# A change to a kernel

A Trainium2 kernel in Tile. Each change is traced through the code before it is run; then its result is given, and at the end why.

## The kernel

This version passes the check below. Parts that the changes do not touch are left out, as marked.

~~~python
import struct
from contextlib import ExitStack
import concourse.bass as bass
import concourse.tile as tile
from concourse import mybir
from concourse.bass import ds
from concourse.masks import make_identity
from concourse._compat import with_exitstack
F32 = mybir.dt.float32
BF16 = mybir.dt.bfloat16
I32 = mybir.dt.int32
U16 = mybir.dt.uint16
# ... lines 13 to 15 left out
PSUM = bass.MemoryType.PSUM
# ... lines 17 to 20 left out
P = 128
# ... lines 22 to 25 left out
def common_path(
# ... lines 27 to 39 left out
    bd: bass.AP,
    out: bass.AP,
    odd: bass.AP,
):
    nc = tc.nc
    N, C = x.shape
# ... lines 46 to 49 left out
    HID = W1.shape[1]
    NX = Wg.shape[1]
    KC = C // P
    KH = HID // P
    EPS = 1e-5
    SLOPE = 0.2
    NB = -(-N // P)
# ... lines 57 to 60 left out
    ND, NC, WIN = 14, 4, 40
    NR = WIN - ND
    NS = NC * P
    T = ND + NC
# ... lines 65 to 76 stand in the diff
    dram = ctx.enter_context(tc.tile_pool(name="scratch", bufs=1, space=DRAM))
    dram4 = ctx.enter_context(tc.tile_pool(name="scratch4", bufs=4, space=DRAM))
    table = dram.tile([N, TW], F32, name="table")
    keys = dram.tile([NWIN, WIN], I32, name="keys")
    by_expert = dram.tile([SPARE + P, RW], F32, name="by_expert")
    ident = const.tile([P, P], F32, name="ident")
    make_identity(nc, ident)
    iota_s = const.tile([P, NS], F32, name="iota_s")
# ... lines 85 to 87 left out
    iota_p = const.tile([P, 1], F32, name="iota_p")
    nc.gpsimd.iota(iota_p, pattern=[[0, 1]], base=0, channel_multiplier=1,
                   allow_small_or_imprecise_dtypes=True)
    slot_of = const.tile([P, NC], F32, name="slot_of")
    nc.gpsimd.iota(slot_of, pattern=[[P, NC]], base=0, channel_multiplier=1,
                   allow_small_or_imprecise_dtypes=True)
    before = const.tile([P, P], F32, name="before")
    nc.vector.tensor_scalar(before, iota_r, iota_p, None, op0=ALU.is_gt)
    ones = const.tile([P, P], F32, name="ones")
    nc.vector.memset(ones, 1.0)
# ... lines 98 to 103 stand in the diff
    blank = const.tile([P, RW], F32, name="blank")
    nc.gpsimd.memset(blank, 0.0)
    nc.gpsimd.memset(blank[:, RW - 1:], float(N))
    first_f = const.tile([P, NB + 1], F32, name="first_f")
    nc.gpsimd.iota(first_f[:, 0:1], pattern=[[0, 1]], base=0, channel_multiplier=KS,
                   allow_small_or_imprecise_dtypes=True)
    first = const.tile([P, NB + 1], I32, name="first")
    nc.gpsimd.iota(first[:, 0:1], pattern=[[0, 1]], base=0, channel_multiplier=KS)
    cnt = const.tile([P, NB], F32, name="cnt")
    late = const.tile([P, NB, 2], F32, name="late")
    bad = const.tile([P, 3], F32, name="bad")
    src_term = const.tile([P, NB, 2 * H, 3], BF16, name="src_term")
    def rows_of(b):
        return min(P, N - b * P)
    def rsqrt(pool, o, var, name):
        n = list(var.shape)
        ve = pool.tile(n, F32, name=name + "ve")
        nc.vector.tensor_scalar(ve, var, EPS, None, op0=ALU.add)
        gi = pool.tile(n, I32, name=name + "gi")
        nc.vector.tensor_single_scalar(gi, ve.bitcast(I32), 1, op=ALU.logical_shift_right)
        nc.vector.tensor_scalar(gi, gi, -1.0, float(0x5F375A00), op0=ALU.mult, op1=ALU.add)
        g = gi.bitcast(F32)
        sq = pool.tile(n, F32, name=name + "sq")
        for it in range(3):
            nc.vector.tensor_mul(sq, g, g)
            nc.vector.scalar_tensor_tensor(sq, sq, -0.5, ve, op0=ALU.mult, op1=ALU.mult)
            nc.vector.scalar_tensor_tensor(o if it == 2 else g, sq, 1.5, g, op0=ALU.add, op1=ALU.mult)
    def thirds(o, v, pool, name):
        piece = pool.tile([3, v.shape[-1]], BF16, name=name, bufs=1)
        for i in range(3):
# ... lines 134 to 136 left out
            else:
                nc.vector.scalar_tensor_tensor(o, piece, ident[:3, i:i + 1], o, op0=ALU.mult, op1=ALU.add)
            if i < 2:
                nc.vector.tensor_sub(v, v, piece)
    with ExitStack() as edges:
        edges.enter_context(tc.manual_schedule())
        plan = []
# ... lines 144 to 150 stand in the diff
        pfix = edges.enter_context(tc.tile_pool(name="pfix", bufs=1, space=PSUM))
        ps2 = edges.enter_context(tc.tile_pool(name="eps2", bufs=2, space=PSUM))
        pff = edges.enter_context(tc.tile_pool(name="pff", bufs=3, space=PSUM))
        fix = pfix.tile([P, 512], F32, name="fix")
# ... lines 155 to 157 left out
        sp = pre.enter_context(tc.tile_pool(name="sort", bufs=1))
        wp = pre.enter_context(tc.tile_pool(name="projw", bufs=3))
        gpool = pre.enter_context(tc.tile_pool(name="projg", bufs=3))
# ... lines 161 to 163 left out
        def load_edges(name, v, fill):
            t = sp.tile([P, ES], I32, name=name)
# ... lines 166 to 170 left out
        if E > E0 * P:
            with nc.allow_non_contiguous_dma(reason="under 128 edges"):
# ... lines 173 to 175 left out
        w_sb = sp.tile([P, KC, TW], F32, name="w_sb")
        nc.scalar.dma_start(out=w_sb[:, :, :HC], in_=W.rearrange("(k p) c -> p k c", p=P))
        a_bc = sp.tile([P, 2 * D], F32, name="a_bc")
        nc.scalar.dma_start(out=a_bc, in_=a.partition_broadcast(P))
        bias = sp.tile([P, TW], F32, name="bias")
        nc.scalar.dma_start(out=bias[:, :HC], in_=Wb.partition_broadcast(P))
# ... lines 182 to 185 left out
        filler = sp.tile([P, KS - ES], I32, name="filler")
# ... lines 187 to 192 left out
        def exchange(v, o, d, flip):
# ... lines 194 to 209 left out
            elif r:
# ... lines 211 to 225 left out
        bufs = [key0.bitcast(F32)] + [keyb if i % 2 == 0 else keya for i in range(len(steps))]
# ... lines 227 to 229 left out
        def keep_keys():
            nc.sync.dma_start(out=by_row[:, :ES], in_=bufs[-1].bitcast(I32))
        bias3 = sp.tile([3, TW], BF16, name="bias3")
        sq = sp.tile([P, KC, H], F32, name="sq")
        top = sp.tile([P, H], F32, name="top")
        junk2 = sp.tile([P, D], F32, name="junk2")
        def columns(k):
            v = bias if k == KC else w_sb[:, k, :]
# ... lines 238 to 303 left out
        def n_xn(b):
            xn = node["xn", b] = wp.tile([P, C], F32, name="xn", bufs=4)
            nc.scalar.activation(xn, chunk("xg", b), AF.Identity, bias=nm[:, b:b + 1], scale=rs[:, b:b + 1])
        def n_turn(b):
            pT = node["pT", b] = ps2.tile([P, 512], F32, name="pm")
            xn = node.pop(("xn", b))
            for k in range(KC):
                nc.tensor.transpose(pT[:, k * P:(k + 1) * P], xn[:, k * P:(k + 1) * P], ident)
        def n_turned(b):
            xT = node["xT", b] = wp.tile([P, KC * P], F32, name="xT")
            nc.scalar.copy(xT, node.pop(("pT", b))[:, :KC * P])
        def n_project(b):
            pW = node["pW", b] = pff.tile([P, 512], F32, name="pf")
            xT = node.pop(("xT", b))
            nc.tensor.matmul(pW[:, :TW], ones_bf[:3, :], bias3, start=True, stop=False)
            for k in range(KC):
                nc.tensor.matmul(pW[:, :TW], xT[:, k * P:(k + 1) * P], w_sb[:, k, :],
                                 start=False, stop=(k == KC - 1))
        def n_row(b):
            if b % CH == 0:
                node["tb", b] = gpool.tile([P, CH, TW], F32, name="tb")
            nc.scalar.copy(chunk("tb", b), node.pop(("pW", b))[:, :TW])
        def n_store(b0):
            n = min(NB, b0 + CH) - b0
            tb = node["tb", b0][:, :n]
            nc.scalar.copy(z_all[:, b0:b0 + n, :], tb[:, :, HC + H:])
# ... lines 330 to 348 left out
        for k in range(KC):
            early(0.1, columns, k)
        early(0.2, bound)
        early(0.3, columns, KC)
# ... lines 353 to 356 left out
        for i, (d, flip) in enumerate(steps):
# ... lines 358 to 367 left out
        for j, b in enumerate(range(n4, NB - 1)):
# ... lines 369 to 394 left out
        def weights():
            pre.close()
            wts = edges.enter_context(tc.tile_pool(name="wts", bufs=1))
            wt["w1"] = wts.tile([P, KC, HID], F32, name="w1_sb")
            nc.sync.dma_start(out=wt["w1"], in_=W1.rearrange("(k p) f -> p k f", p=P))
            wt["b1"] = wts.tile([P, KH], F32, name="b1_sb")
            wt["wg"] = wts.tile([P, KH, G], F32, name="wg_sb")
            nc.vector.memset(wt["wg"], 0.0)
            with nc.allow_non_contiguous_dma(reason="small loads"):
                nc.sync.dma_start(out=wt["b1"], in_=b1.rearrange("(j p) -> p j", p=P))
                nc.sync.dma_start(out=wt["wg"][:, :, :NX], in_=Wg.rearrange("(j p) e -> p j e", p=P))
            wt["bg"] = wts.tile([P, NX], F32, name="bg_bc")
            nc.sync.dma_start(out=wt["bg"], in_=bg.partition_broadcast(P))
            wt["wd"] = wts.tile([P, NX * KH * C], F32, name="wd_sb")
            wt["fold"] = wts.tile([P, NX], F32, name="fold")
            nc.vector.memset(wt["fold"], 0.0)
            for g in range(4):
                nc.vector.tensor_add(wt["fold"], wt["fold"], ident[:, g * G:g * G + NX])
        def expert_weights(e):
# ... lines 414 to 422 stand in the diff
        at(3, 81, lambda: thirds(bd3, wt["v"], fw, "bd_p"))
        for e in range(NX):
            at(3 + e, 80, expert_weights, e)
        win, kept, rows, own, sums, res = {}, {}, {}, {}, {}, {}
        def window(b):
            win[b] = kp.tile([P, WIN], I32, name="win")
# ... lines 429 to 432 left out
        def measure(b):
            w = win[b].bitcast(F32)
            mine = kp.tile([P, WIN], F32, name="mine")
            mark = int(0x40000000 + ((b + 1) << 20))
            nc.vector.tensor_scalar(mine, w, of_bits(mark), None, op0=ALU.is_lt, op1=ALU.add,
# ... lines 438 to 452 stand in the diff
            nc.vector.tensor_copy(late[:, b, :], p_o)
            base = late[:, b, 0:1]
            stop = kp.tile([P, 1], F32, name="stop")
            nc.vector.tensor_add(stop, base, over)
            rest_i = kp.tile([P, NR], I32, name="rest_i")
            nc.vector.tensor_single_scalar(rest_i, w[:, ND:], 0xFFFFF, op=ALU.bitwise_and)
            rest = kp.tile([P, NR + 1], F32, name="rest")
            nc.vector.tensor_scalar(rest[:, :NR], rest_i, 8192.0, None, op0=ALU.add)
            nc.vector.tensor_copy(rest[:, NR:], base)
            pick = kp.tile([P, NS], F32, name="pick")
            nc.vector.tensor_scalar(pick, iota_s, base, None, op0=ALU.is_ge)
            nc.vector.scalar_tensor_tensor(pick, iota_s, stop, pick, op0=ALU.is_lt, op1=ALU.mult)
            top_i = kp.tile([P, ND], I32, name="top_i")
            nc.vector.tensor_single_scalar(top_i, w[:, :ND], 13, op=ALU.logical_shift_right)
            loc = kp.tile([P, T], F32, name="loc", bufs=5)
            nc.vector.tensor_scalar(loc[:, :ND], top_i, float(0x20000 + b * P), None, op0=ALU.subtract)
            kept[b].update(loc=loc, rest=rest, pick=pick)
        def judge():
            nc.vector.tensor_scalar(cnt, cnt, float(WIN - 1), None, op0=ALU.is_gt, op1=ALU.max,
                                    accum_out=bad[:, 0:1])
            nc.vector.tensor_scalar(cnt, late[:, :, 1], float(NS), None, op0=ALU.is_gt, op1=ALU.max,
                                    accum_out=bad[:, 1:2])
            p_bad = fix[:1, 488:491]
# ... lines 476 to 481 stand in the diff
            k["pm"] = ps2.tile([P, 512], F32, name="pm")
            pk = k["pm"][:, :NC * (NR + 1)].rearrange("p (c r) -> p c r", c=NC)
            for c in range(NC):
                nc.tensor.matmul(pk[:, c, :], k["pick"][:, c * P:(c + 1) * P], k["rest"], start=True, stop=True)
        def choose(b):
            k = kept[b]
            loc, dsti = k["loc"], k["dsti"]
            pk = k["pm"][:, :NC * (NR + 1)].rearrange("p (c r) -> p c r", c=NC)
            col = kp.tile([P, NC], F32, name="col")
            nc.vector.tensor_sub(col, slot_of, pk[:, :, NR])
            hit = kp.tile([P, NC, NR], F32, name="hit")
# ... lines 493 to 495 left out
            got = kp.tile([P, NC], F32, name="got")
            nc.vector.tensor_reduce(got, hit, AX.X, ALU.add)
            got_i = kp.tile([P, NC], I32, name="got_i")
# ... lines 499 to 501 left out
            nc.vector.tensor_scalar(loc[:, ND:], got_i, -1.0, None, op0=ALU.add)
        def spread(b):
            k = kept[b]
            pl = k.pop("pm")[:T, 512 - P:]
            nc.tensor.transpose(pl, k["loc"], ident)
            lT = kp.tile([T, P], BF16, name="lT")
            nc.scalar.copy(lT, pl)
            lrow = dram4.tile([T, P], BF16, name="lrow")
            nc.sync.dma_start(out=lrow, in_=lT)
            k["lbc"] = kp.tile([P, T * P], BF16, name="lbc")
            nc.sync.dma_start(out=k["lbc"], in_=lrow.rearrange("t p -> (t p)").partition_broadcast(P))
        def compare(b):
            lbc = kept[b]["lbc"]
            nc.vector.tensor_scalar(lbc, lbc, iota_p, None, op0=ALU.is_equal)
        def factors(b):
            k = kept[b]
            k["ps"] = ps2.tile([P, 512], F32, name="pm")
            p_s = k["ps"][:, :T * 2 * H * 3].rearrange("p (t c) -> p t c", t=T)
            lbc = k.pop("lbc")
# ... lines 521 to 523 left out
        def factor_sums(b):
            k = kept[b]
            k["fs"] = ep.tile([P, T, 2 * H], F32, name="fs")
            p_s = k.pop("ps")[:, :T * 2 * H * 3].rearrange("p (t a i) -> p t a i", t=T, i=3)
            nc.vector.tensor_reduce(k["fs"], p_s, AX.X, ALU.add)
        def fetch(b, q):
            wg = gp.tile([P, HT, TW], F32, name="wg")
            seen["latest"] = "wg"
            for t in range(HT):
                nc.gpsimd.indirect_dma_start(
                    out=wg[:, t, :], out_offset=None, in_=table[:, :],
                    in_offset=bass.IndirectOffsetOnAxis(ap=kept[b]["dsti"][:, q * HT + t:q * HT + t + 1], axis=0))
            rows[b, q] = [wg]
# ... lines 537 to 541 left out
        def compare_back(b, q):
            hot = ep.tile([P, HT, P], F32, name="hot", bufs=3)
            nc.vector.tensor_tensor(hot, iota_ps.unsqueeze(1).to_broadcast([P, HT, P]),
                                    kept[b]["loc"][:, q * HT:(q + 1) * HT].unsqueeze(2).to_broadcast([P, HT, P]),
                                    op=ALU.is_equal)
            rows[b, q].append(hot)
        def weigh(b, q):
            wg = rows[b, q][0]
# ... lines 550 to 553 left out
            nc.vector.tensor_mul(fe, kept[b]["fs"][:, ts, :], wg[:, :, HC:])
            nc.vector.tensor_max(p_w, fe[:, :, :H], fe[:, :, H:])
            nc.scalar.copy(wg[:, :, HC:HC + H], p_w)
            wgv = wg[:, :, :HC].rearrange("p t (h d) -> p t h d", d=D)
            nc.vector.tensor_mul(wgv, wgv, p_w.unsqueeze(3).to_broadcast([P, HT, H, D]))
        def add_up(b, q):
            wg, hot = rows.pop((b, q))
            if q == 0:
                sums[b] = ps2.tile([P, HC + H], F32, name="p_a")
            for t in range(HT):
                nc.tensor.matmul(sums[b], hot[:, t, :], wg[:, t, :HC + H],
                                 start=(q == 0 and t == 0), stop=(q * HT + t == T - 1))
# ... lines 566 to 576 stand in the diff
            xo, wo = own[b][:r, 0, :], own.pop(b)[:r, 1, :]
            p_a = sums.pop(b)
            lone = ep.tile([P, 1], F32, name="lone")
            nc.vector.tensor_scalar(lone[:r], p_a[:r, HC:HC + 1], 0.0, None, op0=ALU.is_equal)
            den = ep.tile([P, H], F32, name="den")
            nc.vector.tensor_scalar(den[:r], p_a[:r, HC:], lone[:r], None, op0=ALU.add)
            nc.vector.reciprocal(den[:r], den[:r])
            nc.vector.scalar_tensor_tensor(xo, wo, lone[:r], xo, op0=ALU.mult, op1=ALU.add)
            for h in range(H):
                hs = slice(h * D, (h + 1) * D)
                nc.vector.scalar_tensor_tensor(o[:, hs], p_a[:r, hs], den[:r, h:h + 1], xo[:, hs],
                                               op0=ALU.mult, op1=ALU.add)
# ... lines 589 to 591 left out
        order = fc.tile([P, NX], F32, name="order")
        nc.gpsimd.iota(order, pattern=[[-1, NX]], base=NX, channel_multiplier=0,
                       allow_small_or_imprecise_dtypes=True)
        heads = fc.tile([P, NX], F32, name="heads")
        nc.gpsimd.iota(heads, pattern=[[CAP, NX]], base=0, channel_multiplier=0,
                       allow_small_or_imprecise_dtypes=True)
        count = fc.tile([P, NX], F32, name="count")
        nc.vector.tensor_copy(count, heads)
        done = fc.tile([1, NX], F32, name="done")
# ... lines 601 to 606 stand in the diff
            tc.add_to_no_dep_group(group, ins)
            seen[group] = 1
        def apart(group):
# ... lines 610 to 617 stand in the diff
            pT = pff.tile([P, 512], F32, name="pf")
            for k in range(KC):
                for i, xn in enumerate(xns):
# ... lines 621 to 631 stand in the diff
                for k in range(KC):
                    nc.tensor.matmul(ph[:, :w], wt["w1"][:, k, j * P:(j + 1) * P], xT[:, k, :w],
# ... lines 634 to 640 stand in the diff
            rr, mom = res[k]["rows"], res[k].pop("mom")
            rsqrt(fw, rr[:, :nb, C + 1], mom[:, :nb, 1], "n2")
            nc.vector.scalar_tensor_tensor(rr[:, :nb, C], mom[:, :nb, 0], -1.0, rr[:, :nb, C + 1],
                                           op0=ALU.mult, op1=ALU.mult)
            nc.vector.tensor_copy(rr[:, :nb, C + 3], token[:, bs[0]:bs[0] + nb])
# ... lines 646 to 687 stand in the diff
            lg = res[k]["lg"][:, :nb]
            mx = res[k]["mx"] = fw.tile([P, FB], F32, name="mx")
            nc.vector.tensor_reduce(mx[:, :nb], lg, AX.X, ALU.max)
            nc.vector.tensor_sub(lg, lg, mx[:, :nb].unsqueeze(2).to_broadcast([P, nb, NX]))
        def g_exp(k):
            lg = res[k]["lg"][:, :len(blocks_of(k))]
            nc.scalar.activation(lg, lg, AF.Exp)
        def g_choose(k):
            bs = blocks_of(k)
            nb = len(bs)
            lg, mx = res[k].pop("lg")[:, :nb], res[k].pop("mx")[:, :nb]
            mxb = mx.unsqueeze(2).to_broadcast([P, nb, NX])
            sx = fw.tile([P, FB], F32, name="sx")[:, :nb]
            nc.vector.tensor_reduce(sx, lg, AX.X, ALU.add)
            nc.vector.reciprocal(sx, sx)
            nc.vector.tensor_mul(lg, lg, sx.unsqueeze(2).to_broadcast([P, nb, NX]))
            nc.vector.tensor_reduce(mx, lg, AX.X, ALU.max)
            nc.vector.tensor_copy(res[k]["rows"][:, :nb, C + 2], mx)
            ordb = order.unsqueeze(1).to_broadcast([P, nb, NX])
            nc.vector.tensor_tensor(lg, lg, mxb, op=ALU.is_equal)
            nc.vector.tensor_mul(lg, lg, ordb)
            nc.vector.tensor_reduce(mx, lg, AX.X, ALU.max)
            oh = res[k]["oh"] = fw.tile([P, FB, NX], F32, name="oh")
            r = rows_of(bs[-1])
# ... lines 712 to 716 left out
        def g_count(k):
            nb = len(blocks_of(k))
            ohf = res[k]["oh"][:, :nb].rearrange("p b e -> p (b e)")
            pr = res[k]["pr"] = pff.tile([P, 512], F32, name="pf")
            nc.tensor.matmul(pr[:, :nb * NX], before, ohf, start=True, stop=True)
            nc.tensor.matmul(pr[:, 64:64 + nb * NX], ones, ohf, start=True, stop=True)
        def g_place(k):
            nb = len(blocks_of(k))
            oh, pr = res[k].pop("oh"), res[k].pop("pr")
            p_bef = pr[:, :nb * NX].rearrange("p (b e) -> p b e", e=NX)
            p_tot = pr[:, 64:64 + nb * NX].rearrange("p (b e) -> p b e", e=NX)
            at = fw.tile([P, FB + 1, NX], F32, name="at")
# ... lines 729 to 734 left out
            place = fw.tile([P, FB], F32, name="place")
            nc.vector.tensor_reduce(place[:, :nb], at[:, :nb], AX.X, ALU.add)
            place_i = res[k]["place"] = fw.tile([P, FB], I32, name="place_i")
            nc.vector.tensor_copy(place_i[:, :nb], place[:, :nb])
        def g_send(k):
            place_i, rr = res[k].pop("place"), res[k].pop("rows")
            for i, b in enumerate(blocks_of(k)):
                r = rows_of(b)
                apart("rows")
# ... lines 744 to 746 left out
                distinct(st.ins, "rows")
        def pad_lists():
            end_i = fw.tile([1, NX], I32, name="end_i")
            nc.vector.tensor_copy(end_i, count[:1])
            for e in range(NX):
                _, eo = nc.values_load_multi_w_load_instructions(
                    end_i[:, e:e + 1], engines=[SP], min_val=0, max_val=SPARE - P,
                    skip_runtime_bounds_check_because="a list holds N rows at most")
                st = nc.sync.dma_start(out=by_expert[ds(eo[0], P), :], in_=blank)
                distinct(st.ins, "rows")
        def tabulate(k, n, last):
            if last:
                pad_lists()
            full_i = fw.tile([1, NX], I32, name="full_i")
            nc.vector.tensor_scalar(full_i, count[:1], float(P - 1 if last else 0), None, op0=ALU.add)
            nc.vector.tensor_single_scalar(full_i, full_i, 7, op=ALU.logical_shift_right)
            upto = fw.tile([1, NX + 1], F32, name="upto")
            nc.vector.memset(upto[:, :1], 0.0)
            avail = fw.tile([1, NX], F32, name="avail")
# ... lines 766 to 771 stand in the diff
            nc.vector.tensor_add(done, shift, upto[:, 1:])
            past = fw.tile([1, NMAX, NX + 1], F32, name="past")[:, :n]
            nc.vector.tensor_tensor(past, upto.unsqueeze(1).to_broadcast([1, n, NX + 1]),
                                    iota_s[:1, :n].unsqueeze(2).to_broadcast([1, n, NX + 1]), op=ALU.is_le)
            tab_f = fw.tile([1, 2, NMAX], F32, name="tab_f")[:, :, :n]
            nc.vector.tensor_reduce(tab_f[:, 0, :], past[:, :, 1:], AX.X, ALU.add)
            pickd = fw.tile([1, NMAX, NX], F32, name="pickd")[:, :n]
            nc.vector.tensor_sub(pickd, past[:, :, :NX], past[:, :, 1:])
# ... lines 780 to 786 stand in the diff
                nc.vector.tensor_add(tab_f[:, 1, :], tab_f[:, 1, :], spare)
                nc.vector.tensor_scalar(tab_f[:, 0, :], tab_f[:, 0, :], float(NX - 1), None, op0=ALU.min)
            who = res[k]["who"] = fw.tile([1, NMAX, 2], I32, name="who")
            nc.vector.tensor_scalar(who[:, :n, 0], tab_f[:, 0, :], float(KH * C), None, op0=ALU.mult)
            nc.vector.tensor_scalar(who[:, :n, 1], tab_f[:, 0, :], float(C), None, op0=ALU.mult)
            where = res[k]["where"] = fw.tile([1, NMAX], I32, name="where")
            nc.vector.tensor_scalar(where[:, :n], tab_f[:, 1, :], float(P), None, op0=ALU.mult)
        def w_load(k, t0, nt):
# ... lines 795 to 817 stand in the diff
                who[0:1, t0 + i, 0:1], engines=[PE], min_val=0, max_val=(NX - 1) * KH * C,
                skip_runtime_bounds_check_because=reason)
            _, bo = nc.values_load_multi_w_load_instructions(
                who[0:1, t0 + i, 1:2], engines=[PE], min_val=0, max_val=(NX - 1) * C,
                skip_runtime_bounds_check_because=reason)
            py = res[k]["py", t0, i] = pff.tile([P, 512], F32, name="pf")
            nc.tensor.matmul(py[:, :C], ones_bf[:3, :], bd3[:, ds(bo[0], C)], start=True, stop=False)
            for j in range(KH):
                nc.tensor.matmul(py[:, :C], hT[:, j, i * P:(i + 1) * P],
                                 wt["wd"][:, ds(wo[0] + j * C, C)], start=False, stop=(j == KH - 1))
# ... lines 828 to 834 stand in the diff
                                           op0=ALU.mult, op1=ALU.add)
        def w_send(k, t0, i):
            apart("out")
            st = nc.gpsimd.indirect_dma_start(
                out=out[:, :], out_offset=bass.IndirectOffsetOnAxis(ap=res[k]["idx", t0][:, i:i + 1], axis=0),
                in_=res[k].pop(("y", t0, i)), in_offset=None, bounds_check=N - 1, oob_is_err=False)
            distinct(st.ins, "out")
        for b in range(NB):
# ... lines 843 to 853 left out
            at(u + 3, 62, owned, b)
            for q in range(3):
                at(u + q, 30, fetch, b, q)
                at(u + q + 1, 48, compare_back, b, q)
# ... lines 858 to 915 stand in the diff
def gat_then_ffn_kernel(
    ctx: ExitStack,
    tc: tile.TileContext,
    x: bass.AP,
# ... lines 920 to 929 left out
    bd: bass.AP,
    out: bass.AP,
):
    keep = ctx.enter_context(tc.tile_pool(name="keep", bufs=1))
    odd = keep.tile([1, 1], I32, name="odd")
    common_path(tc, x, src, dst, W, Wb, a, W1, b1, Wg, bg, Wd, bd, out, odd)
    flag = tc.nc.values_load(odd[0:1, 0:1], min_val=0, max_val=1,
                             skip_runtime_bounds_check_because="a flag, 0 or 1")
    with tc.If(flag > 0):
        general_path(tc, x, src, dst, W, Wb, a, W1, b1, Wg, bg, Wd, bd, out)
@with_exitstack
def general_path(
# ... lines 942 to 954 left out
    bd: bass.AP,
    out: bass.AP,
):
    nc = tc.nc
    N, C = x.shape
# ... lines 960 to 963 left out
    HID = W1.shape[1]
    NX = Wg.shape[1]
    KC = C // P
    KH = HID // P
    EPS = 1e-5
    SLOPE = 0.2
    NB = -(-N // P)
    NBP = NB + 1
    EC = -(-E // P)
    G = 4
# ... lines 974 to 980 left out
    const = ctx.enter_context(tc.tile_pool(name="g_const", bufs=1))
    dram = ctx.enter_context(tc.tile_pool(name="g_scratch", bufs=1, space=DRAM))
    table = dram.tile([N, TW], F32, name="table")
    slots = dram.tile([P * NT, 2], I32, name="slots")
    ident = const.tile([P, P], F32, name="ident")
    make_identity(nc, ident)
    iota_r = const.tile([P, P], F32, name="iota_r")
    nc.gpsimd.iota(iota_r, pattern=[[1, P]], base=0, channel_multiplier=0,
                   allow_small_or_imprecise_dtypes=True)
    iota_p = const.tile([P, 1], F32, name="iota_p")
    nc.gpsimd.iota(iota_p, pattern=[[0, 1]], base=0, channel_multiplier=1,
                   allow_small_or_imprecise_dtypes=True)
    eps_t = const.tile([P, 1], F32, name="eps_t")
    nc.vector.memset(eps_t, EPS)
    nbig = const.tile([P, 1], F32, name="nbig")
    nc.vector.memset(nbig, -BIG)
    acc = const.tile([P, NBP * AW], F32, name="acc")
    accv = acc.rearrange("p (b h d) -> p b h d", h=H, d=DA)
    state = const.tile([P, NBP * SW], F32, name="state")
    statev = state.rearrange("p (b s) -> p b s", s=SW)
    norm2 = const.tile([P, NB, 2], F32, name="norm2")
    loc = const.tile([P, NT], F32, name="loc")
    rec = const.tile([P, NT, 2], I32, name="rec")
    tile_blk = const.tile([1, NT], I32, name="tile_blk")
# ... lines 1005 to 1018 left out
    with ExitStack() as sort:
        sp = sort.enter_context(tc.tile_pool(name="g_sort", bufs=1))
# ... lines 1021 to 1044 left out
        before = sp.tile([P, P], F32, name="before")
        nc.vector.tensor_scalar(before, iota_r, iota_p, None, op0=ALU.is_gt)
        upto = sp.tile([P, P], F32, name="upto")
        nc.vector.tensor_scalar(upto, iota_r, iota_p, None, op0=ALU.is_ge)
        ones = sp.tile([P, P], F32, name="ones")
# ... lines 1050 to 1069 left out
        nc.tensor.matmul(p_all, ones, row, start=True, stop=True)
        p_pre = sps.tile([P, NBP], F32, name="p_pre")
        nc.tensor.matmul(p_pre, before, row, start=True, stop=True)
        nt_all = tiles_of(p_all, P, "nt_all")
        last = sp.tile([P, NBP], F32, name="last")
        nc.vector.tensor_tensor_scan(last, nt_all, nt_all, 0.0, op0=ALU.add, op1=ALU.max)
# ... lines 1076 to 1093 left out
        for t0 in range(0, NT, 512):
# ... lines 1095 to 1126 left out
        wp = sort.enter_context(tc.tile_pool(name="g_projw", bufs=3))
        pps = sort.enter_context(tc.tile_pool(name="g_projps", bufs=2, space=PSUM))
# ... lines 1129 to 1134 left out
        for b in range(NB):
# ... lines 1136 to 1139 left out
            xn = wp.tile([P, C], F32, name="xn")
            nc.vector.tensor_scalar(xn[:r], xt[:r], mv[:r, 0:1], rs[:r], op0=ALU.subtract, op1=ALU.mult)
            pT = pps.tile([P, KC, P], F32, name="pT")
            for k in range(KC):
                nc.tensor.transpose(pT[:, k, :r], xn[:r, k * P:(k + 1) * P], ident[:r, :r])
            xT = wp.tile([P, KC, P], F32, name="xT")
# ... lines 1146 to 1166 left out
    wts = ctx.enter_context(tc.tile_pool(name="g_wts", bufs=1))
# ... lines 1168 to 1181 left out
    with ExitStack() as edges:
        gp = edges.enter_context(tc.tile_pool(name="g_gath", bufs=3))
# ... lines 1184 to 1188 left out
        def scores(t0):
# ... lines 1190 to 1209 left out
            _, blk_of = nc.values_load_multi_w_load_instructions(
# ... lines 1211 to 1259 left out
        for t0 in range(G, NT + G, G):
# ... lines 1261 to 1287 left out
    with ExitStack() as ffn:
        fc = ffn.enter_context(tc.tile_pool(name="g_ffnc", bufs=1))
        fw = ffn.enter_context(tc.tile_pool(name="g_ffnw", bufs=2))
        fo = ffn.enter_context(tc.tile_pool(name="g_ffno", bufs=3))
        q1 = ffn.enter_context(tc.tile_pool(name="g_fps1", bufs=1, space=PSUM))
# ... lines 1293 to 1296 left out
        for b0 in range(0, NB, 4):
            bs = range(b0, min(NB, b0 + 4))
            rows = [rows_of(b) for b in bs]
            ntok = sum(rows)
            xT = fw.tile([P, KC, 4 * P], F32, name="xT2")
            xns = []
            for b, r in zip(bs, rows):
                xn = fo.tile([P, C], F32, name="xn2", bufs=6)
# ... lines 1305 to 1309 left out
            for k in range(KC):
                pT = q1.tile([P, 4 * P], F32, name="pT2")
# ... lines 1312 to 1314 left out
            hT = fw.tile([P, KH, 4 * P], F32, name="hT")
# ... lines 1316 to 1322 left out
            pl = q1.tile([P, 4, NX], F32, name="pl")
            lg = fw.tile([P, 4, NX], F32, name="lg")
# ... lines 1325 to 1362 left out
                    py = q2.tile([P, 2, C], F32, name="py")
# ... lines 1364 to 1393 left out
~~~

## The check

Each version is built for the chip and then run in the instruction-level simulator with its race detector on. The run must end, and the outputs must be finite and agree with the reference within bounds. A version can fail by a data race, a semaphore race, a deadlock, NaN or inf, wrong values, a read of memory that it has not written, or a refusal by the build. The simulator fills memory that was never written with NaN and refuses most reads of bytes that still belong to an earlier tile. Tile gives a tile its slot at its first write; tiles of one tag take their slots in the order in which the code first writes them, while other ready work may be reordered; a deadlock over slots is found when the kernel is built.

## Change 1, to the kernel above

~~~diff
--- before.py
+++ after.py
@@ -65,12 +65,14 @@
     HT = T // 3
     TW = HC + 2 * H
     FB = 4
-    NPH = -(-NB // FB)
+    NPH = -(-(NB - 1) // FB) + 1
     G = P // 4
     RW = C + 4
     CAP = (-(-N // P) + 1) * P
     SPARE = NX * CAP
     NMAX = 2 * NX
+    TILES = (N + NX * (P - 1)) // P - 1
+    LAG = NX * P // 2
     SPREAD = 60.0
     NWIN = -(-P * KS // WIN)
     const = ctx.enter_context(tc.tile_pool(name="const", bufs=1))
@@ -98,6 +100,8 @@
     token = const.tile([P, NB], F32, name="token")
     nc.gpsimd.iota(token, pattern=[[P, NB]], base=0, channel_multiplier=1,
                    allow_small_or_imprecise_dtypes=True)
+    before_bf = const.tile([P, P], BF16, name="before_bf")
+    nc.vector.tensor_copy(before_bf, before)
     ones_bf = const.tile([P, P], BF16, name="ones_bf")
     nc.gpsimd.memset(ones_bf, 1.0)
     bd3 = const.tile([3, NX * C], BF16, name="bd3")
@@ -144,7 +148,7 @@
         def at(slot, place, fn, *args):
             plan.append((slot, place, len(plan), fn, args))
         kp = edges.enter_context(tc.tile_pool(name="keyp", bufs=2))
-        gp = edges.enter_context(tc.tile_pool(name="gath", bufs=6))
+        gp = edges.enter_context(tc.tile_pool(name="gath", bufs=5))
         ep = edges.enter_context(tc.tile_pool(name="edge", bufs=2))
         fc = edges.enter_context(tc.tile_pool(name="ffnc", bufs=1))
         fw = edges.enter_context(tc.tile_pool(name="ffnw", bufs=2))
@@ -414,9 +418,8 @@
             wdv = wt["wd"].rearrange("p (e j c) -> p e j c", e=NX, c=C)
             nc.sync.dma_start(out=wdv[:, e], in_=Wd[e].rearrange("(j p) c -> p j c", p=P))
         def expert_bias():
-            v = fw.tile([P, KH, 2 * P], F32, name="hT").rearrange("p j t -> p (j t)")[:3, :NX * C]
-            nc.sync.dma_start(out=v, in_=bd.rearrange("e c -> (e c)").partition_broadcast(3))
-            wt["v"] = v
+            wt["v"] = hT.rearrange("p j t -> p (j t)")[:3, :NX * C]
+            nc.sync.dma_start(out=wt["v"], in_=bd.rearrange("e c -> (e c)").partition_broadcast(3))
         wt = {}
         at(1, 80, weights)
         at(1, 81, expert_bias)
@@ -438,15 +441,15 @@
                                     accum_out=cnt[:, b:b + 1])
             nc.vector.tensor_add(first_f[:, b + 1:b + 2], first_f[:, b:b + 1], cnt[:, b:b + 1])
             nc.vector.tensor_copy(first[:, b + 1:b + 2], first_f[:, b + 1:b + 2])
-            over = kp.tile([P, 1], F32, name="over")
+            over = kp.tile([P, 1], BF16, name="over")
             nc.vector.tensor_scalar(over, cnt[:, b:b + 1], float(-ND), 0.0, op0=ALU.add, op1=ALU.max)
             dsti = kp.tile([P, T], I32, name="dsti", bufs=5)
             nc.vector.tensor_single_scalar(dsti[:, :ND], win[b][:, :ND], 0x1FFF, op=ALU.bitwise_and)
             kept[b] = {"over": over, "dsti": dsti}
         def prefix(b):
             p_o = kept[b]["po"] = fix[:, 480 + 2 * (b % 4):482 + 2 * (b % 4)]
-            nc.tensor.matmul(p_o[:, 0:1], before, kept[b]["over"], start=True, stop=True)
-            nc.tensor.matmul(p_o[:, 1:2], ones, kept[b]["over"], start=True, stop=True)
+            nc.tensor.matmul(p_o[:, 0:1], before_bf, kept[b]["over"], start=True, stop=True)
+            nc.tensor.matmul(p_o[:, 1:2], ones_bf, kept[b]["over"], start=True, stop=True)
         def split(b):
             w = win.pop(b)
             over, p_o = kept[b]["over"], kept[b]["po"]
@@ -476,6 +479,7 @@
             nc.tensor.matmul(p_bad, ones[:, :1], bad, start=True, stop=True)
             odd_f = fc.tile([1, 1], F32, name="odd_f")
             nc.vector.tensor_reduce(odd_f, p_bad, AX.X, ALU.max)
+            nc.vector.tensor_tensor(odd_f, odd_f, over, op=ALU.max)
             nc.vector.tensor_scalar(odd, odd_f, 0.0, None, op0=ALU.is_gt)
         def gather_late(b):
             k = kept[b]
@@ -566,11 +570,12 @@
         def finish(b):
             kept.pop(b)
             r = rows_of(b)
-            k, i = b // FB, b % FB
+            k = -(-b // FB)
+            i = b - blocks_of(k)[0]
             if i == 0:
                 res[k] = {"rows": fw.tile([P, FB, RW], F32, name="res"),
                           "mom": fw.tile([P, FB, 2], F32, name="mom")}
-                if N < (k + 1) * FB * P:
+                if blocks_of(k)[-1] == NB - 1 and N % P:
                     nc.vector.memset(res[k]["rows"], 0.0)
                     nc.vector.memset(res[k]["mom"], 0.0)
             o = res[k]["rows"][:r, i, :]
@@ -601,6 +606,7 @@
         nc.vector.tensor_scalar(done, heads[:1], 1.0 / P, None, op0=ALU.mult)
         seen = {}
         idle = fc.tile([1, 1], F32, name="idle")
+        over = fc.tile([1, 1], F32, name="over")
         def distinct(ins, group):
             if group in seen:
                 tc.declare_no_dep(ins, group=group, reason="places are distinct")
@@ -610,8 +616,9 @@
             if seen.get("latest") == group:
                 nc.gpsimd.memset(idle, 0.0)
             seen["latest"] = group
-        def normed(v, name):
-            xn = fw.tile([P, C], F32, name=name)
+        hT = fc.tile([P, KH, FB * P], F32, name="hT")
+        def normed(v):
+            xn = fw.tile([P, C], F32, name="xnf", bufs=4)
             nc.scalar.activation(xn, v[:, :C], AF.Identity, bias=v[:, C:C + 1], scale=v[:, C + 1:C + 2])
             return xn
         def turn(xns):
@@ -621,11 +628,10 @@
                     nc.tensor.transpose(pT[:, (k * len(xns) + i) * P:(k * len(xns) + i + 1) * P],
                                         xn[:, k * P:(k + 1) * P], ident)
             return pT
-        def turned(pT, n):
-            xT = fw.tile([P, KC, 2 * P], F32, name="xT")
-            nc.scalar.copy(xT[:, :, :n * P], pT[:, :KC * n * P].rearrange("p (k t) -> p k t", k=KC))
-            return xT
-        def hidden(xT, hT, n, js):
+        def turned(xT, pT, i, n):
+            nc.scalar.copy(xT[:, :, 2 * i * P:(2 * i + n) * P],
+                           pT[:, :KC * n * P].rearrange("p (k t) -> p k t", k=KC))
+        def hidden(xT, n, js):
             w = n * P
             for j in js:
                 ph = pff.tile([P, 512], F32, name="pf")
@@ -634,7 +640,7 @@
                                      start=(k == 0), stop=(k == KC - 1))
                 nc.scalar.activation(hT[:, j, :w], ph[:, :w], AF.Gelu, bias=wt["b1"][:, j:j + 1])
         def blocks_of(k):
-            return range(k * FB, min(NB, (k + 1) * FB))
+            return range(max(0, (k - 1) * FB + 1), min(NB, k * FB + 1))
         def g_norm(k):
             bs = blocks_of(k)
             nb = len(bs)
@@ -646,42 +652,36 @@
         def pair_of(k, i):
             return range(2 * i, min(2 * i + 2, len(blocks_of(k))))
         def g_xn(k, i):
-            res[k]["xn", i] = [normed(res[k]["rows"][:, j, :], "xng") for j in pair_of(k, i)]
+            res[k]["xn", i] = [normed(res[k]["rows"][:, j, :]) for j in pair_of(k, i)]
         def g_turn(k, i):
             res[k]["pT", i] = turn(res[k].pop(("xn", i)))
         def g_turned(k, i):
-            res[k]["xT", i] = turned(res[k].pop(("pT", i)), len(pair_of(k, i)))
-        def g_hidden(k, i, part):
-            if part == 0:
-                res[k]["hT", i] = fw.tile([P, KH, 2 * P], F32, name="hT")
-            xT = res[k]["xT", i] if part == 0 else res[k].pop(("xT", i))
-            hidden(xT, res[k]["hT", i], len(pair_of(k, i)), range(part * KH // 2, (part + 1) * KH // 2))
-        def g_logits(k, i):
-            w = len(pair_of(k, i)) * P
-            hT = res[k].pop(("hT", i))
-            plg = pff.tile([P, 512], F32, name="pf")
+            if i == 0:
+                res[k]["xT"] = fw.tile([P, KC, FB * P], F32, name="xT")
+            turned(res[k]["xT"], res[k].pop(("pT", i)), i, len(pair_of(k, i)))
+        def g_hidden(k, part):
+            hidden(res[k]["xT"], len(blocks_of(k)), range(part * KH // 4, (part + 1) * KH // 4))
+        def g_logits(k):
+            w = len(blocks_of(k)) * P
+            plg = res[k]["plg"] = pff.tile([P, 512], F32, name="pf")
             for j in range(KH):
                 g = j % 4
                 nc.tensor.matmul(plg[g * G:(g + 1) * G, :w], wt["wg"][:, j, :], hT[:, j, :w],
                                  start=(j < 4), stop=(j >= KH - 4), tile_position=(0, g * G))
-            res[k]["plg", i] = plg
-        def g_logits_out(k, i):
-            w = len(pair_of(k, i)) * P
-            lgT = fw.tile([P, 2 * P], F32, name="lgT")
-            nc.scalar.copy(lgT[:, :w], res[k].pop(("plg", i))[:, :w])
-            res[k]["lgT", i] = lgT
-        def g_fold(k, i):
-            lgT = res[k].pop(("lgT", i))
-            pl = pff.tile([P, 512], F32, name="pf")
-            for n, _ in enumerate(pair_of(k, i)):
+        def g_logits_out(k):
+            w = len(blocks_of(k)) * P
+            lgT = res[k]["lgT"] = fw.tile([P, FB * P], F32, name="lgT", bufs=1)
+            nc.scalar.copy(lgT[:, :w], res[k].pop("plg")[:, :w])
+        def g_fold(k):
+            lgT = res[k].pop("lgT")
+            pl = res[k]["pl"] = pff.tile([P, 512], F32, name="pf")
+            for n, _ in enumerate(blocks_of(k)):
                 nc.tensor.matmul(pl[:, n * NX:(n + 1) * NX], lgT[:, n * P:(n + 1) * P], wt["fold"], start=True, stop=True)
-            res[k]["pl", i] = pl
-        def g_bias(k, i):
-            n = len(pair_of(k, i))
-            if i == 0:
-                res[k]["lg"] = fw.tile([P, FB, NX], F32, name="lg")
-            nc.vector.tensor_add(res[k]["lg"][:, 2 * i:2 * i + n],
-                                 res[k].pop(("pl", i))[:, :n * NX].rearrange("p (b e) -> p b e", e=NX),
+        def g_bias(k):
+            n = len(blocks_of(k))
+            res[k]["lg"] = fw.tile([P, FB, NX], F32, name="lg")
+            nc.vector.tensor_add(res[k]["lg"][:, :n],
+                                 res[k].pop("pl")[:, :n * NX].rearrange("p (b e) -> p b e", e=NX),
                                  wt["bg"].unsqueeze(1).to_broadcast([P, n, NX]))
         def g_max(k):
             nb = len(blocks_of(k))
@@ -766,6 +766,8 @@
             nc.vector.tensor_copy(avail, full_i)
             nc.vector.tensor_sub(avail, avail, done)
             nc.vector.tensor_tensor_scan(upto[:, 1:], avail, avail, 0.0, op0=ALU.add, op1=ALU.max)
+            if last:
+                nc.vector.tensor_scalar(over, upto[:, NX:], float(-n), None, op0=ALU.add)
             nc.vector.tensor_scalar(upto[:, 1:], upto[:, 1:], float(n), None, op0=ALU.min)
             shift = fw.tile([1, NX], F32, name="shift")
             nc.vector.tensor_sub(shift, done, upto[:, :NX])
@@ -780,7 +782,7 @@
             nc.vector.tensor_mul(pickd, pickd, shift.unsqueeze(1).to_broadcast([1, n, NX]))
             nc.vector.tensor_reduce(tab_f[:, 1, :], pickd, AX.X, ALU.add)
             nc.vector.tensor_add(tab_f[:, 1, :], tab_f[:, 1, :], iota_s[:1, :n])
-            if last:
+            if n:
                 spare = fw.tile([1, NMAX], F32, name="spare")[:, :n]
                 nc.vector.tensor_scalar(spare, tab_f[:, 1, :], -1.0, float(SPARE // P), op0=ALU.mult, op1=ALU.add)
                 nc.vector.tensor_mul(spare, spare, past[:, :, NX])
@@ -795,23 +797,21 @@
             _, ro = nc.values_load_multi_w_load_instructions(
                 res[k]["where"][0:1, t0:t0 + nt], engines=[SP], min_val=0, max_val=SPARE,
                 skip_runtime_bounds_check_because="a tile of a list, or the spare tile")
-            sr = res[k]["sr", t0] = fw.tile([P, 2, RW], F32, name="sr", bufs=4)
+            sr = res[k]["sr", t0] = fw.tile([P, FB, RW], F32, name="sr")
             for i in range(nt):
                 nc.sync.dma_start(out=sr[:, i, :], in_=by_expert[ds(ro[i], P), :])
-        def w_xn(k, t0, nt):
+        def w_xn(k, t0, i, nt):
             sr = res[k]["sr", t0]
-            res[k]["wxn", t0] = [normed(sr[:, i, :], "xnr") for i in range(nt)]
-        def w_turn(k, t0, nt):
-            res[k]["wpT", t0] = turn(res[k].pop(("wxn", t0)))
-        def w_turned(k, t0, nt):
-            res[k]["wxT", t0] = turned(res[k].pop(("wpT", t0)), nt)
+            res[k]["wxn", t0, i] = [normed(sr[:, j, :]) for j in range(2 * i, min(nt, 2 * i + 2))]
+        def w_turn(k, t0, i, nt):
+            res[k]["wpT", t0, i] = turn(res[k].pop(("wxn", t0, i)))
+        def w_turned(k, t0, i, nt):
+            if i == 0:
+                res[k]["wxT", t0] = fw.tile([P, KC, FB * P], F32, name="xT")
+            turned(res[k]["wxT", t0], res[k].pop(("wpT", t0, i)), i, min(2, nt - 2 * i))
         def w_hidden(k, t0, nt, part):
-            if part == 0:
-                res[k]["whT", t0] = fw.tile([P, KH, 2 * P], F32, name="hT")
-            xT = res[k]["wxT", t0] if part == 0 else res[k].pop(("wxT", t0))
-            hidden(xT, res[k]["whT", t0], nt, range(part * KH // 2, (part + 1) * KH // 2))
+            hidden(res[k]["wxT", t0], nt, range(part * KH // 4, (part + 1) * KH // 4))
         def w_expert(k, t0, i):
-            hT = res[k]["whT", t0]
             who = res[k]["who"]
             reason = "an expert's number, at most NX - 1"
             _, wo = nc.values_load_multi_w_load_instructions(
@@ -828,7 +828,7 @@
         def w_out(k, t0, i):
             sr = res[k]["sr", t0]
             if i == 0:
-                idx = res[k]["idx", t0] = fw.tile([P, 2], I32, name="idx", bufs=4)
+                idx = res[k]["idx", t0] = fw.tile([P, FB], I32, name="idx")
                 nc.vector.tensor_copy(idx, sr[:, :, C + 3])
             y = res[k]["y", t0, i] = fw.tile([P, C], F32, name="y", bufs=3)
             nc.vector.scalar_tensor_tensor(y, res[k].pop(("py", t0, i))[:, :C], sr[:, i, C + 2:C + 3], sr[:, i, :C],
@@ -858,58 +858,51 @@
                 at(u + q + 1, 50, weigh, b, q)
                 at(u + q + 2, 32, add_up, b, q)
             at(u + 5, 14, finish, b)
-        at(3 * NB + 1, 90, judge)
         worked = 0
+        u = [3 * blocks_of(k)[-1] + 5 for k in range(NPH)]
         for k in range(NPH):
             bs = blocks_of(k)
-            u = 3 * bs[-1] + 5
+            v = u[k]
             last = k == NPH - 1
-            at(u, 34, g_norm, k)
+            at(v, 34, g_norm, k)
             for i in range(-(-len(bs) // 2)):
-                at(u + 2 * i, 52, g_xn, k, i)
-                at(u + 2 * i + 1, 38, g_turn, k, i)
-                at(u + 2 * i + 1, 54, g_turned, k, i)
-                at(u + 2 * i + 2, 20, g_hidden, k, i, 0)
-                at(u + 2 * i + 3, 20, g_hidden, k, i, 1)
-                at(u + 2 * i + 4, 36, g_logits, k, i)
-                at(u + 2 * i + 4, 56, g_logits_out, k, i)
-                at(u + 2 * i + 5, 36, g_fold, k, i)
-                at(u + 2 * i + 6, 12, g_bias, k, i)
-            v = u + 2 * -(-len(bs) // 2) + 4
-            at(v, 35, g_max, k)
-            at(v, 58, g_exp, k)
-            at(v + 1, 35, g_choose, k)
-            at(v + 2, 36, g_count, k)
-            at(v + 3, 35, g_place, k)
-            at(v + 4, 44, g_send, k)
-            rows_in = min(N, (k + 1) * FB * P)
-            goal = (N + NX * (P - 1)) // P if last else max(0, (rows_in - NX * (P - 1)) // P)
-            n = goal - worked
-            worked = goal
+                at(v + 0.5 * i, 52, g_xn, k, i)
+                at(v + 1 + 0.5 * i, 38, g_turn, k, i)
+                at(v + 1 + 0.5 * i, 54, g_turned, k, i)
+            for q in range(4):
+                at(v + 2 + q, 20, g_hidden, k, q)
+            at(v + 6, 19, g_logits, k)
+            at(v + 6, 56, g_logits_out, k)
+            at(v + 7, 36, g_fold, k)
+            at(v + 8, 12, g_bias, k)
+            at(v + 8, 35, g_max, k)
+            at(v + 8, 58, g_exp, k)
+            at(v + 9, 35, g_choose, k)
+            at(v + 10, 36, g_count, k)
+            at(v + 11, 35, g_place, k)
+            at(v + 12, 44, g_send, k)
+            rows_in = min(N, (bs[-1] + 1) * P)
+            n = (TILES if last else max(0, (rows_in - LAG) // P)) - worked
+            worked += n
             if n == 0:
                 continue
-            at(v + 4, 35, tabulate, k, n, last)
-            if k < NPH - 3:
-                s0, gap, lead = v + 8, 4, 3
-            elif k < NPH - 2:
-                s0, gap, lead = v + 10, 2, 3
-            elif not last:
-                s0, gap, lead = v + 5, 2, 1
-            else:
-                s0, gap, lead = max(v + 5, s0 + gap), 2, 1
-            for i in range(-(-n // 2)):
-                t0, nt = 2 * i, min(2, n - 2 * i)
-                at(s0 - lead, 64, w_load, k, t0, nt)
-                at(s0, 52, w_xn, k, t0, nt)
-                at(s0 + 1, 38, w_turn, k, t0, nt)
-                at(s0 + 1, 54, w_turned, k, t0, nt)
-                at(s0 + 2, 20, w_hidden, k, t0, nt, 0)
-                at(s0 + 3, 20, w_hidden, k, t0, nt, 1)
+            at(v + 12, 35 if not last else 46, tabulate, k, n, last)
+            s0 = v + 14 if last else u[k + 1] + 4
+            for t0 in range(0, n, FB):
+                nt = min(FB, n - t0)
+                at(s0 - (3 if not last else 1), 64, w_load, k, t0, nt)
+                for i in range(-(-nt // 2)):
+                    at(s0 + 0.5 * i, 52, w_xn, k, t0, i, nt)
+                    at(s0 + 1 + 0.5 * i, 38, w_turn, k, t0, i, nt)
+                    at(s0 + 1 + 0.5 * i, 54, w_turned, k, t0, i, nt)
+                for q in range(4):
+                    at(s0 + 2 + q, 20, w_hidden, k, t0, nt, q)
                 for j in range(nt):
-                    at(s0 + 4 + j, 22, w_expert, k, t0, j)
-                    at(s0 + 5 + j, 11, w_out, k, t0, j)
-                    at(s0 + 5 + j, 45, w_send, k, t0, j)
-                s0 += gap
+                    at(s0 + 6 + j, 22, w_expert, k, t0, j)
+                    at(s0 + 7 + j, 11, w_out, k, t0, j)
+                    at(s0 + 7 + j, 45, w_send, k, t0, j)
+                s0 += 4 + nt
+        at(v + 12, 47, judge)
         for _, _, _, fn, args in sorted(plan):
             fn(*args)
 @with_exitstack
~~~

### Trace

1. Hunks in order.
- NPH is recounted; TILES and LAG are new.
- `before_bf` is a new const [P,P] BF16.
- Pool gath goes from 6 to 5 bufs.
- `expert_bias` borrows `hT`.
- `over` in `measure` becomes BF16, and `prefix` uses BF16 stationary operands.
- `judge` maxes in a shared `over`.
- `finish` and `blocks_of` get a one-block phase 0.
- `hT` becomes a single fc tile [P,KH,512]; tag xnf has 4 bufs; xT is [P,KC,512].
- `g_*` works per phase instead of per pair; lgT has bufs=1.
- `tabulate` writes `over`, and its spare block always runs.
- `sr` becomes [P,FB,RW] with 2 bufs, `idx` [P,FB]; the `w_*` steps take batches of four.
- The plan is rewritten, with `judge` at the end.

2. Phases. `range(max(0, (k - 1) * FB + 1), min(NB, k * FB + 1))` gives 0:[0], 1:[1..4], 2:[5..8]. `k = -(-b // FB)` gives b=0→0, b=1→1, b=4→1, b=5→2, and `i = b - blocks_of(k)[0]` gives 0, 0, 3, 0. They agree. The memset runs only for the phase that holds a partial last block, before any row of it is written.

3. Is `over` one name with two owners? `measure` and `split` each assign a local `over`. `judge` and `tabulate` assign none, so both see the fc tile. It is written under `if last:` at (v+12, 46) and read by `judge` at (v+12, 47), provided the last n is nonzero. `upto[:, NX:]` is [1,1], matching it, and is read before the clamp by `float(n)`. Closed.

4. `prefix` in BF16. cnt is at most WIN=40, so `over` is at most 26, an exact integer in BF16. `before_bf` holds 0/1 and `ones_bf` ones. Both matmul operands are BF16 and PSUM holds fp32 sums. `tensor_add(stop, base, over)` mixes dtypes on VectorE, which computes in fp32. Closed.

5. One `hT` for all. `expert_bias` loads it at slot 1 and `thirds` consumes it at (3, 81). The first `g_hidden` is at u[0]+2 = 7. Later, `g_hidden(k+1)` occupies u[k+1]+2..5 and `g_logits(k+1)` is (u[k+1]+6, 19). `w_hidden` q=0 of phase k has s0+2 = u[k+1]+6 at place 20, so it comes just after. `w_expert` runs at u[k+1]+10..13, and the next full phase's `g_hidden` comes at u[k+1]+14. With one batch per phase no user overwrites a live value. In the last phase, `w_hidden` of the next batch is at s0+8+2 = s0+10, place 20, while `w_expert` ends at s0+9. Closed.

6. PSUM tag pf, three slots. `plg` is written at place 19 and copied out at 56; the four `w_hidden` parts between use the other two slots, each freed by its Gelu. `py` is freed by `w_out` at place 11 of the next slot, before the next `w_expert` at 22. No circular wait appears in the printed order.

7. Space in fw, fc and gath. `hT` goes from two of KH·1 KiB to one of KH·2 KiB: equal. xng+xnr become xnf ×4: equal. `sr` goes from 4×2 rows to 2×4 rows: equal. lgT is equal. xT grows by KC·2 KiB over its two slots, and gath gives back one HT·TW·4 buffer. On balance the space does not grow.

8. Is the spare arithmetic right with `if n:`? For an index at or past `upto[NX]`, `past` is all ones, `pickd` is 0, and tab_f[:,1] becomes iota + (SPARE//P − iota) = SPARE//P. The expert number is clamped to NX−1. The write of the spare rows of `by_expert` lies in a left-out part, so its time is not seen here. A shortfall of tiles raises `over` and sends the run to the general path.

9. How many tiles does a batch hold? `n = (TILES if last else max(0, (rows_in - LAG) // P)) - worked`, then `nt = min(FB, n - t0)`. NX is not printed. Take NX=8, where LAG=512:
- k=0: rows_in=128, n=0.
- k=1: rows_in=640, (640−512)//128 = 1, so n=1 and nt=1.
- k=2: rows_in=1152, goal 5, so n=4 and nt=4.

With NX=4, LAG=256 and k=1 gives 384//128 = 3, so nt=3. With NX=6, LAG=384 and k=1 gives nt=2. So the first nonempty batch is short for each of these. It would be full only where 1 − NX/2 is a multiple of 4.

10. Who fills a short `sr`? The tile is `fw.tile([P, FB, RW], F32, name="sr")`, and the only writer shown is `for i in range(nt): nc.sync.dma_start(out=sr[:, i, :], ...)`. For nt=1 it fills sr[:, 0, :]; sr[:, 1:4, :] gets nothing. `w_xn` stops at `min(nt, 2 * i + 2)`, `turned` at n, and `hidden` at `w = n * P`, so these stay inside. `w_out` does not: at i == 0 it runs `nc.vector.tensor_copy(idx, sr[:, :, C + 3])`, with `idx` [P,FB]. That reads columns 0..3, three of which no instruction wrote for this tile.

11. Could those bytes hold something harmless? This is the first `sr`, in a fresh slot of fw, whose pool is opened once, so the bytes are unwritten. For a later short batch the slot still holds the earlier `sr`'s bytes, which are also refused. The unused `idx` columns never reach `w_send`, but the read itself has happened.

12. Did the earlier form share this? It read `sr[:, :, C + 3]` of a [P,2,RW] tile, which is short only for an odd n. Its nonlast goals are floor((512(k+1) − 127·NX)/128) = 4(k+1) − NX for small NX: multiples of 4 for NX=4 or 8, so those n are even. The last batch must also have been even, and at most NMAX = 2·NX. With NB = 4m+1 and NX=8 the last n was (NB+7) − (4m−8) = 16, all pairs full, consistent with the pass. The new counts for the same size are 1, 4, ..., and at the end TILES − worked = (4m+7) − (4m−7) = 14, i.e. 4, 4, 4, 2. So both the first and the last batch are short. N is not printed, but a run with every batch full would need NX ≡ 2 mod 8 and a matching last n; at NB = 4m+1, with at least NX rows in the last block, that n is 5 for NX=2 and 17 for NX=10, neither a multiple of 4.

13. Remaining places. `w_load` comes at s0−3 = u[k+1]+1 = v+13 for full phases, after `g_send` at v+12. Its dynamic read follows the stores through Tile's tracking. `judge` uses the last v. No other fault is found.

14. Weighing. The read in step 10 occurs on every schedule, as soon as the first short batch reaches `w_out`, ahead of any wrong output; the values are not used afterwards. NaN in those bytes is the same event under another name, since the cause is unwritten memory. The forecast is a refused read of never-written bytes of `sr`. The remaining doubt is the unprinted N and NX.

Verdict before the run: it reads memory that it has not written, or goes out of bounds (chance of passing: 12 in 100).

### Result

The version read memory that it had not written, or went out of bounds.

~~~text
RuntimeError: Attempt to read data for sbuf tensor sr_3609 (id: 642) accessed memory that's partially uninitialized
~~~

## Trying a fix

Step 10 found this fault. The message's `sr_3609` is an `sr` tile of a short batch, "partially uninitialized" because only its first `nt` of `FB` rows were loaded. `w_out` must receive `nt` and bound its index copy by it; filling unused rows would only add work.

~~~diff
--- before.py
+++ after.py
@@ -826,9 +826,9 @@
                 nc.tensor.matmul(py[:, :C], hT[:, j, i * P:(i + 1) * P],
                                  wt["wd"][:, ds(wo[0] + j * C, C)], start=False, stop=(j == KH - 1))
-        def w_out(k, t0, i):
+        def w_out(k, t0, i, nt):
             sr = res[k]["sr", t0]
             if i == 0:
                 idx = res[k]["idx", t0] = fw.tile([P, FB], I32, name="idx")
-                nc.vector.tensor_copy(idx, sr[:, :, C + 3])
+                nc.vector.tensor_copy(idx[:, :nt], sr[:, :nt, C + 3])
             y = res[k]["y", t0, i] = fw.tile([P, C], F32, name="y", bufs=3)
             nc.vector.scalar_tensor_tensor(y, res[k].pop(("py", t0, i))[:, :C], sr[:, i, C + 2:C + 3], sr[:, i, :C],
@@ -900,5 +900,5 @@
                 for j in range(nt):
                     at(s0 + 6 + j, 22, w_expert, k, t0, j)
-                    at(s0 + 7 + j, 11, w_out, k, t0, j)
+                    at(s0 + 7 + j, 11, w_out, k, t0, j, nt)
                     at(s0 + 7 + j, 45, w_send, k, t0, j)
                 s0 += 4 + nt
~~~

Each index column copied now belongs to a row that `w_load` filled, and `w_send` uses only columns below `nt`. The other printed readers of `sr` are bounded likewise. No tile or slot is added. What remains is what the early stop may have hidden: the spare rows of `by_expert`, now needed before the last phase and written in a left-out part, and wrong values in the later batches. The build had completed, so a slot deadlock is unlikely. Chance of passing: 84 in 100.

The patched version passed the check.

The run confirms that bounding the index copy by `nt` cures the refused read; a chip was not run. `w_load` fills every row that the copy now reads. The patch adds no order and gives up no overlap and no part of the change. The pass also shows that the spare rows of `by_expert`, whose writer is left out, caused no failure in this check. No other printed read of `sr` needs mending.

## Why change 1 failed

The deciding rule, that a read of unwritten memory is refused, is the checker's, shown by the message. Before the change the same whole-tile copy stood over a two-row tile, and pairs that were all full kept it safe. By the code, `w_send` uses only column `i` of `idx`, with `i` below `nt`, so the extra columns reach no output: only the checker objects. A chip was not run.

The trace in hindsight. The forecast was right, and step 10 decided it: it set the `nt` writes against the four-row read. Steps 9 and 12 recount correctly for the values of NX that they try, but rest on guessed NX and N, which the printed code does not give; their rule for a full first batch holds for even NX only, since NX = 1 gives (640 − 64)//128 = 4.

Step 6 is false where it says "the four `w_hidden` parts between use the other two slots". `g_logits` and `g_logits_out` both sit in slot v+6, at places 19 and 56; `w_hidden` has parts at u[k+1]+6, +7, +8 and +9, so only the first lies between. Step 1 is too broad where it says "`g_*` works per phase instead of per pair": `g_xn`, `g_turn` and `g_turned` still take a pair `i`.

Step 5 is too broad where it says "With one batch per phase no user overwrites a live value". It counts with a last phase of four blocks, and N is not printed. If the last phase held three, its first `g_hidden` would stand at u[k+1]+11, place 20, where k+1 is the phase before it. For a batch of four, the `w_expert` steps of phase k at u[k+1]+11..13, place 22, would still have to read the `hT` that it overwrites.

Step 8 rested on left-out lines for the spare rows. The patched version keeps the shared `hT`, the BF16 `prefix` and the spare arithmetic, so its pass shows that they cause no failure in this check, with the N and NX that it uses. The pass does not show whether `flag` was set and `general_path` ran, so it is weaker evidence for the values that the common path computes.

To carry over. When a change widens a tile that is filled in batches, check every whole-tile read against the number of rows the loads write for a short batch, and work out the batch counts at the first and last phase.
